# A change to a kernel

A Trainium2 kernel in raw Bass. Each change is traced through the code before it is run; then its result is given, and at the end why.

## The inputs

From the reference program:

~~~python
kernel_name = 'mk_adj_preln_d1_adj_r2_df2ebb'
_drawn_inputs = setup_inputs
def setup_inputs(seed: int=0):
    np.random.seed(seed)
    _w = jnp.asarray
    def _rec_inputs():
        import jax
        import jax.numpy as jnp
        _gk = jax.random.key(seed)
        x = -0.0001538 + 1 * jax.random.normal(jax.random.fold_in(_gk, 1), (32, 256, 384), jnp.float32)
        _a = jax.random.bernoulli(jax.random.fold_in(_gk, 2), 0.0625, (32, 256, 256))
        _a = jnp.logical_or(_a, jnp.eye(256, dtype=bool))
        adj = _a
        return (x, adj)
    x, adj = _rec_inputs()
    def _L0_gnn_setup():
        import jax, jax.numpy as jnp
        import numpy as np
        B, S, H = (4, 1024, 384)
        NUM_HEADS = 6
        HEAD_SIZE = H // NUM_HEADS
        NEG = -9000000000000000.0
        def _heads(x):
            b, s, _ = x.shape
            return x.reshape(b, s, NUM_HEADS, HEAD_SIZE).transpose(0, 2, 1, 3)
        key = jax.random.key(seed)
        ks = jax.random.split(key, 10)
        seq_inputs = jax.random.normal(ks[0], (B, S, H), dtype=jnp.float32)
        gm = jax.random.randint(ks[1], (B, S, S), 0, 2) > 0
        graph_mask = gm | jnp.eye(S, dtype=bool)[None]
        sc = 1.0 / np.sqrt(H)
        Wq = jax.random.normal(ks[2], (H, H), dtype=jnp.float32) * sc
        bq = jnp.zeros((H,), dtype=jnp.float32)
        Wk = jax.random.normal(ks[3], (H, H), dtype=jnp.float32) * sc
        bk = jnp.zeros((H,), dtype=jnp.float32)
        Wv = jax.random.normal(ks[4], (H, H), dtype=jnp.float32) * sc
        bv = jnp.zeros((H,), dtype=jnp.float32)
        Wf = jax.random.normal(ks[5], (H, H), dtype=jnp.float32) * sc
        bf = jnp.zeros((H,), dtype=jnp.float32)
        return {'seq_inputs': seq_inputs, 'Wq': Wq, 'bq': bq, 'Wk': Wk, 'bk': bk, 'Wv': Wv, 'bv': bv, 'Wf': Wf, 'bf': bf, 'graph_mask': graph_mask}
    _L0_gnn_all = _L0_gnn_setup()
    _L0_gnn_in = {k: v for k, v in _L0_gnn_all.items() if k in ('Wq', 'bq', 'Wk', 'bk', 'Wv', 'bv', 'Wf', 'bf')}
    del _L0_gnn_all
    return {'x': x, 'adj': adj, 'L0_gnn_Wq': _L0_gnn_in['Wq'], 'L0_gnn_bq': _L0_gnn_in['bq'], 'L0_gnn_Wk': _L0_gnn_in['Wk'], 'L0_gnn_bk': _L0_gnn_in['bk'], 'L0_gnn_Wv': _L0_gnn_in['Wv'], 'L0_gnn_bv': _L0_gnn_in['bv'], 'L0_gnn_Wf': _L0_gnn_in['Wf'], 'L0_gnn_bf': _L0_gnn_in['bf']}
def setup_inputs(seed=0):
    import zlib
    import numpy as np
    out = dict(_drawn_inputs(seed))
    spreads = {'L0_gnn_bq': (0.0, 0.8),
     'L0_gnn_bk': (0.0, 0.8),
     'L0_gnn_bv': (0.0, 0.1),
     'L0_gnn_bf': (0.0, 0.1)}
    factors = {}
    for name, (base, spread) in spreads.items():
        noise = np.random.default_rng([zlib.crc32(name.encode()), seed]).standard_normal(out[name].shape)
        drawn = base * np.exp(spread * noise) if base else spread * noise
        out[name] = jnp.asarray(drawn.astype(out[name].dtype))
    for name, factor in factors.items():
        out[name] = (out[name] * factor).astype(out[name].dtype)
    return out
~~~

## The kernel

This version passes the check below. Parts that the changes do not touch are left out, as marked.

~~~python
import math
from contextlib import ExitStack
import concourse.bass as bass
from concourse import mybir
F32 = mybir.dt.float32
F16 = mybir.dt.float16
I32 = mybir.dt.int32
# ... lines 8 to 14 stand in the diff
NEG = -9000000000000000.0
H_SCALE = 2.0 ** 10
P_SCALE = 2.0 ** 14
P_RAISE = math.log(P_SCALE)
PE_UNITS = (0, 3)
# ... lines 20 to 27 stand in the diff
    B, S, H = x.shape
    D = H // HEADS
    C = H // P
    QT = S // P
    V1 = D + 1
# ... lines 33 to 35 left out
    assert D * 2 == P and QT == 2 and C == 3 and B % 2 == 0
    ctx = ExitStack()
    with ctx:
        def sb(name, shape, dt):
            return ctx.enter_context(nc.sbuf_tensor(name, shape, dt))
        def bank(name):
            return ctx.enter_context(nc.psum_tensor(name, [P, 512], F32))
        def sem(name):
            return ctx.enter_context(nc.semaphore(name))
        w_raw = sb("w_raw", [P, 4, C, H], F32)
        w_hi = sb("w_hi", [P, 4, C, H], F16)
        w_lo = sb("w_lo", [P, 4, C, H], F16)
        qk_bias = sb("qk_bias", [P, 2, C], F32)
        qk_bias_s = sb("qk_bias_s", [P, 2, C], F32)
        bv_col = sb("bv_col", [P, C], F32)
        bv_wide = sb("bv_wide", [P, C, P], F32)
        bf_row = sb("bf_row", [1, H], F32)
        ones_row = sb("ones_row", [1, P], F32)
        bf_full = sb("bf_full", [P, H], F32)
        zeros = sb("zeros", [P, P], F32)
# ... lines 56 to 68 stand in the diff
        qkv_ratio = sb("qkv_ratio", [P, 3], F32)
        logit_product = sb("logit_product", [P, 2], F32)
        logit_unscale = sb("logit_unscale", [P, 1], F32)
        mask_scale = sb("mask_scale", [P, 1], F32)
        out_unscale = sb("out_unscale", [P, 1], F32)
        x_in = [sb(f"x_in{p}", [P, QT, H], F32) for p in range(RING)]
        adj_in = [sb(f"adj_in{p}", [P, QT, S], adj.dtype) for p in range(2)]
        residual = [sb(f"residual{p}", [P, QT, H], F32) for p in range(RING)]
# ... lines 77 to 82 left out
        normed = sb("normed", [P, QT, H], F32)
# ... lines 84 to 89 left out
        v_lo = [sb(f"v_lo{p}", [P, QT, HEADS, D], F16) for p in range(2)]
# ... lines 91 to 97 left out
        context = [sb(f"context{t}", [P, HEADS, D], F32) for t in range(QT)]
        ct_hi = [sb(f"ct_hi{t}", [P, C, P], F16) for t in range(QT)]
        ct_lo = [sb(f"ct_lo{t}", [P, C, P], F16) for t in range(QT)]
        result = [sb(f"result{t}", [P, H], F32) for t in range(QT)]
        score_bank = [bank("scores0"), bank("scores1")]
        pt_bank = bank("probs_t")
        ctx_bank = bank("ctx")
        ring = [bank(f"ring{n}") for n in range(4)]
        R_HT = ring[0:2]
        R_QK = [ring[0], ring[3], ring[2]]
        R_V = [ring[3], ring[2]]
        R_CT = [ring[1], ring[0]]
        R_OUT = [ring[1], ring[3]]
        ctx_ps = ctx_bank[:, 0:HEADS * V1].rearrange("p (h d) -> p h d", h=HEADS)
        w_in = [sem(f"w_in{n}") for n in range(4)]
        small_in = sem("small_in")
        x_loaded = [sem(f"x_loaded{p}") for p in range(RING)]
        adj_loaded = [sem(f"adj_loaded{p}") for p in range(2)]
        heads_placed = [sem(f"heads_placed{j}") for j in range(C)]
        p_placed = [sem(f"p_placed{u}") for u in range(UNITS)]
        out_stored = [sem(f"out_stored{t}") for t in range(QT)]
        zeros_placed = sem("zeros_placed")
# ... lines 120 to 129 stand in the diff
        bf_ready = sem("bf_ready")
        ones_ready = sem("ones_ready")
        passed = sem("passed")
        moments = sem("moments")
# ... lines 134 to 136 left out
        mask_ready = sem("mask_ready")
# ... lines 138 to 145 left out
        v_ready = sem("v_ready")
        v_hi_ready = sem("v_hi_ready")
        v_lo_ready = sem("v_lo_ready")
# ... lines 149 to 165 left out
        class Batch:
            def __init__(self, i, k):
                self.i, self.k, self.parity, self.slot = i, k, k % 2, k % RING
            def __add__(self, n):
                return Batch(self.i, self.k + n)
            def exists(self):
                return not isinstance(self.i, int) or 0 <= self.k < B
            def index(self):
                return self.i * RING + self.k
            def count(self, per, extra=0):
                assert isinstance(self.i, int) or self.k * per + extra > 0
                return self.i * (RING * per) + (self.k * per + extra)
            def dma_count(self, buffers):
                return self.i * (16 * RING // buffers) + (self.k // buffers + 1) * 16
        def wait(eng, s, value):
            if not isinstance(value, int) or value > 0:
                eng.wait_ge(s, value)
        FIRST_IN_LOOP = 3
        TURNS = (B - 8) // RING
        assert B % RING == 0 and TURNS > 0
# ... lines 186 to 196 stand in the diff
                    cycle(Batch(i, FIRST_IN_LOOP + n))
            for k in range(FIRST_IN_LOOP + RING * TURNS, B + 2):
                cycle(Batch(0, k))
        def nth_dma(u):
# ... lines 201 to 213 left out
        def _(sp):
            def load_x(b):
                sp.dma_start(x_in[b.slot][:], x_v[b.index()]).then_inc(x_loaded[b.slot], 16)
            def load_adj(b):
                sp.dma_start(adj_in[b.parity][:], adj_v[b.index()]).then_inc(adj_loaded[b.parity], 16)
            def store(b, t):
                wait(sp, result_ready, b.count(2, t + 1))
                alone(sp)
                sp.dma_start(out_v[b.index(), t], result[t][:]).then_inc(out_stored[t], 16)
            def place_heads(b, j):
                wait(sp, qk_hi_ready, b.count(C, j + 1))
                wait(sp, qk_lo_ready, b.count(C, j + 1))
                alone(sp)
                for a in range(2):
                    own = slice(D * a, D * a + D)
                    other = slice(D - D * a, 2 * D - D * a)
                    dst, src = heads[b.parity][:, 2 * j + a], split[j]
                    sp.dma_start(dst[own], src[own, 1:4]).then_inc(heads_placed[j], 16)
                    sp.dma_start(dst[other, 0:2], src[own, 0:3:2]).then_inc(heads_placed[j], 16)
            def transpose_probs(b, u):
                if u in PE_UNITS:
                    return
                wait(sp, p_lo_ready, b.count(len(DMA_UNITS), nth_dma(u)))
                alone(sp)
                sp.dma_start_transpose(p_cols[u][:].rearrange("p w a s q -> p (w a s) q"),
# ... lines 239 to 260 stand in the diff
                    place_heads(b, 2)
                if before:
                    transpose_probs(b + -1, 4)
                if (b + -2).exists():
# ... lines 265 to 267 left out
                if here:
                    transpose_probs(b, 0)
                if (b + -2).exists():
                    store(b + -2, 1)
                if here and (b + 4).exists():
                    wait(sp, residual_ready, b.count(2, 2))
                    alone(sp)
                    load_x(b + 4)
                if here:
                    transpose_probs(b, 1)
                if front:
                    place_heads(b + 1, 0)
                if here:
# ... lines 281 to 283 left out
                if (b + 3).exists() and front:
                    wait(sp, mask_ready, (b + 1).count(2, 2))
# ... lines 286 to 290 left out
            for t in range(QT):
                sp.wait_ge(out_stored[t], 16 * (B + 1))
        @block.gpsimd
        def _(pool):
            def normalise(b):
                wait(pool, var_ready, b.count(2, 2))
                pool.tensor_tensor(rstd[:], var_s[:], half[:], ALU.pow).then_inc(rstd_ready, 1)
                pool.wait_ge(rstd_ready, b.count(1, 1))
                wait(pool, ht_ready, b.count(2, 0))
                alone(pool)
                for t in range(QT):
                    pool.tensor_scalar(normed[:, t], x_in[b.slot][:, t], neg_mean[:, t:t + 1],
                                       rstd[:, t:t + 1], ALU.add, ALU.mult).then_inc(norm_ready, 1)
            def make_mask(b):
                wait(pool, adj_loaded[b.parity], b.dma_count(2))
                wait(pool, logits_ready, (b + -1).count(2 * UNITS, 0))
                alone(pool)
                for t in range(QT):
                    pool.tensor_scalar(mask[b.parity][:, t], adj_in[b.parity][:, t], -1.0,
                                       mask_scale[:, 0:1], ALU.add, ALU.mult).then_inc(mask_ready, 1)
            def split_lo(b, j):
                wait(pool, qk_hi_ready, b.count(C, j + 1))
                pool.tensor_tensor(split[j][:, 0:4:3, :], qk32[j][:], split[j][:, 1:3, :],
                                   ALU.subtract).then_inc(qk_lo_ready, 1)
            def add_bias(b):
                wait(pool, x_loaded[b.slot], b.dma_count(RING))
                if (b + -RING).exists():
                    wait(pool, result_ready, (b + -RING).count(2, 2))
                for t in range(QT):
                    pool.tensor_tensor(residual[b.slot][:, t], x_in[b.slot][:, t], bf_full[:],
                                       ALU.add).then_inc(residual_ready, 1)
# ... lines 322 to 327 left out
            pool.memset(ident[:], 0.0).then_inc(pool_const, 1)
            pool.memset(half[:], -0.5).then_inc(pool_const, 1)
            pool.memset(ones_row[:], 1.0).then_inc(pool_const, 1)
            pool.memset(p_raise[:], P_RAISE).then_inc(pool_const, 1)
            pool.wait_ge(pool_const, 4)
# ... lines 333 to 344 stand in the diff
                    normalise(b + 2)
                if here:
                    probs_lo(b, 0)
                if front:
                    make_mask(b + 1)
                if here:
                    probs_lo(b, 1)
                if front:
                    split_lo(b + 1, 0)
                if here:
# ... lines 355 to 364 stand in the diff
                    add_bias(b + 1)
                if here:
                    probs_lo(b, 4)
                if front:
                    split_lo(b + 1, 2)
            cycles(pool, cycle)
        @block.scalar
        def _(act):
            def exps(b, u):
                if u < 3:
                    if (b + -1).exists():
# ... lines 376 to 383 left out
                for a in range(2):
                    act.activation(probs[u % 3][:, a], logits[u % 3][:, a], ACT.Exp,
                                   bias=raised[u % 3][:, a:a + 1], scale=-1.0).then_inc(probs_ready, 1)
            def probs_hi(b, u):
                if u in PE_UNITS:
                    wait(act, pt_ready, b.count(len(PE_UNITS), nth_pe(u)))
                    act.activation(p_cols[u][:, 0].rearrange("p a s q -> p (a s q)"), pt_bank[:],
                                   ACT.Copy).then_inc(pt_hi_ready, 1)
                    return
                wait(act, probs_ready, b.count(2 * UNITS, 2 * u + 2))
                act.activation(p_rows[u][:, 0], probs[u % 3][:], ACT.Copy).then_inc(p_hi_ready, 1)
            def h_hi_part(b):
                for n, (c0, c1, src) in enumerate(((0, 2, R_HT[0]), (2, 3, R_HT[1]))):
                    wait(act, ht_ready, b.count(2, n + 1))
                    act.activation(h_hi[b.parity][:, c0:c1].rearrange("p c s -> p (c s)"),
                                   src[:, 0:(c1 - c0) * S], ACT.Relu).then_inc(h_hi_ready, 1)
            def qk_full(b, j):
                wait(act, qk_ready, b.count(C, j + 1))
                for n in range(2):
                    act.activation(qk32[j][:, n], R_QK[j][:, n * S:(n + 1) * S], ACT.Identity,
                                   bias=qk_bias_s[:, n, j:j + 1], scale=qkv_ratio[:, n:n + 1])\
                       .then_inc(qk32_ready, 1)
            def v_hi_part(b, t):
                wait(act, v_ready, b.count(2, t + 1))
                act.activation(v_hi[b.parity][:, t, :, 0:D], R_V[t][:, 0:H].rearrange("p (h d) -> p h d", d=D),
                               ACT.Copy, scale=qkv_ratio[:, 2:3]).then_inc(v_hi_ready, 1)
            def context_hi(b, t):
                wait(act, ct_ready, b.count(2, t + 1))
                act.activation(ct_hi[t][:].rearrange("p c q -> p (c q)"), R_CT[t][:, 0:H],
                               ACT.Copy).then_inc(ct_hi_ready, 1)
# ... lines 414 to 442 stand in the diff
                    probs_hi(b, 0)
                if front:
                    qk_full(b + 1, 0)
                if here:
# ... lines 447 to 449 left out
                if here:
                    exps(b, 2)
                if front:
                    qk_full(b + 1, 1)
# ... lines 454 to 467 stand in the diff
                    context_hi(b + -1, 1)
                if here:
                    exps(b, 5)
                if front:
                    v_hi_part(b + 1, 0)
            cycles(act, cycle)
        @block.vector
        def _(dve):
            chain = [0]
            def step(*instructions):
                for i in instructions:
                    i.then_inc(dve_chain, 1)
                chain[0] += len(instructions)
                dve.wait_ge(dve_chain, chain[0])
            def mask_and_max(b, u):
                t, j = u // C, u % C
                wait(dve, scores_ready, b.count(UNITS, u + 1))
                if u == 0:
                    wait(dve, mask_ready, b.count(2, 2))
                wait(dve, probs_ready, b.count(2 * UNITS, 2 * u - 4))
                alone(dve)
                for a in range(2):
                    dve.tensor_tensor_reduce(
                        out=logits[u % 3][:, a], in0=score_bank[u % 2][:, a * S:(a + 1) * S],
                        in1=mask[b.parity][:, t], scale=logit_unscale[:, 0:1], scalar=FAR,
                        op0=ALU.add, op1=ALU.min, accum_out=least[u % 3][:, a:a + 1]).then_inc(logits_ready, 1)
# ... lines 494 to 507 left out
            def qk_hi_part(b, j):
                wait(dve, qk32_ready, b.count(2 * C, 2 * j + 2))
                dve.tensor_copy(split[j][:, 1:3], qk32[j][:]).then_inc(qk_hi_ready, 1)
            def v_lo_part(b, t):
                wait(dve, v_hi_ready, b.count(2, t + 1))
                dve.scalar_tensor_tensor(
                    out=v_lo[b.parity][:, t], in0=R_V[t][:, 0:H].rearrange("p (h d) -> p h d", d=D),
                    scalar=qkv_ratio[:, 2:3], in1=v_hi[b.parity][:, t, :, 0:D],
                    op0=ALU.mult, op1=ALU.subtract).then_inc(v_lo_ready, 1)
            def divide(b, t):
                wait(dve, ctx_ready, b.count(UNITS, C * (t + 1)))
                dve.reciprocal(inv_sum[t][:], ctx_ps[:, :, D]).then_inc(inv_ready, 1)
                dve.wait_ge(inv_ready, b.count(2, t + 1))
                dve.tensor_tensor(context[t][:], ctx_ps[:, :, 0:D],
                                  inv_sum[t][:].unsqueeze(2).to_broadcast([P, HEADS, D]),
                                  ALU.mult).then_inc(context_ready, 1)
# ... lines 524 to 528 left out
            def finish(b, t):
# ... lines 530 to 532 left out
                dve.scalar_tensor_tensor(out=result[t][:], in0=R_OUT[t][:, 0:H], scalar=out_unscale[:, 0:1],
                                         in1=residual[b.slot][:, t], op0=ALU.mult,
                                         op1=ALU.add).then_inc(result_ready, 1)
            def layer_stats(b, parts):
                if 0 in parts:
                    wait(dve, x_loaded[b.slot], b.dma_count(RING))
                for t in parts:
                    dve.bn_stats(out=stats[:, t], in_=x_in[b.slot][:, t]).then_inc(moments, 1)
                if 1 not in parts:
                    return
                for t in range(QT):
                    dve.wait_ge(moments, b.count(4, t + 1))
                    alone(dve)
                    dve.bn_aggr(out=mean_var[:, t], in_=stats[:, t]).then_inc(moments, 1)
                dve.wait_ge(moments, b.count(4, 4))
                wait(dve, norm_ready, b.count(2, 0))
                dve.tensor_scalar(var_s[:], mean_var[:, :, 1], EPS, H_SCALE ** -2, ALU.add,
                                  ALU.mult).then_inc(var_ready, 1)
                dve.tensor_scalar(neg_mean[:], mean_var[:, :, 0], -1.0, None,
                                  ALU.mult).then_inc(var_ready, 1)
            def weight_peak(n, out):
# ... lines 554 to 565 stand in the diff
                    out=w_lo[:, n, :, cols], in0=w_raw[:, n, :, cols], scalar=w_scale(n),
                    in1=w_hi[:, n, :, cols], op0=ALU.mult, op1=ALU.subtract).then_inc(w_lo_ready, 1)
# ... lines 568 to 638 stand in the diff
                    qk_hi_part(b + 1, 0)
                if here:
# ... lines 641 to 648 stand in the diff
                    divide(b + -1, 1)
                if front:
# ... lines 651 to 663 stand in the diff
                    layer_stats(b + 3, (1,))
# ... lines 665 to 671 stand in the diff
                    finish(b + -1, 0)
                    context_lo(b + -1, 1)
                if front:
                    v_lo_part(b + 1, 0)
            cycles(dve, cycle)
        @block.tensor
        def _(pe):
            def three(out_ap, a_hi, a_lo, m_hi, m_lo, first, last):
                pe.matmul(out_ap, a_hi, m_hi, start=first, stop=False)
                pe.matmul(out_ap, a_hi, m_lo, start=False, stop=False)
                return pe.matmul(out_ap, a_lo, m_hi, start=False, stop=last)
            def transpose_h(b):
                for t in range(QT):
                    wait(pe, norm_ready, b.count(2, t + 1))
                for n, (c0, c1, dst) in enumerate(((0, 2, R_HT[0]), (2, 3, R_HT[1]))):
                    if (b + -3).exists():
# ... lines 688 to 691 left out
                    for c in range(c0, c1):
                        for t in range(QT):
                            o = (c - c0) * S + t * P
                            mm = pe.transpose(dst[:, o:o + P], normed[:, t, c * P:(c + 1) * P], ident[:])
                    mm.then_inc(ht_ready, 1)
            def project_qk(b, j, parts=(0, 1)):
                if j == 0:
                    wait(pe, h_lo_ready, b.count(2, 2))
                if j == 1 and (b + -3).exists():
                    wait(pe, result_ready, (b + -3).count(2, 2))
                if j == 2 and (b + -1).exists():
# ... lines 703 to 709 stand in the diff
                                   h_hi[b.parity][:, c], h_lo[b.parity][:, c], c == 0, c == C - 1)
                if 1 in parts:
# ... lines 712 to 718 stand in the diff
                for c in chunks:
                    tok = slice(t * P, (t + 1) * P)
                    mm = three(R_V[t][:, 0:H], h_hi[b.parity][:, c, tok], h_lo[b.parity][:, c, tok],
                               w_hi[:, 2, c], w_lo[:, 2, c], c == 0, c == C - 1)
                if C - 1 in chunks:
                    mm.then_inc(v_ready, 1)
            def scores(b, u):
# ... lines 726 to 729 left out
                for a in range(2):
# ... lines 731 to 734 left out
                    mm = pe.matmul(o, q, h[:, 2], start=False, stop=True)
                mm.then_inc(scores_ready, 1)
            def transpose_probs(b, u):
                wait(pe, pt_lo_ready, b.count(len(PE_UNITS), nth_pe(u) - 1))
                for a in range(2):
                    wait(pe, probs_ready, b.count(2 * UNITS, 2 * u + a + 1))
                    for s in range(QT):
                        o = (a * QT + s) * P
                        mm = pe.transpose(pt_bank[:, o:o + P], probs[u % 3][:, a, s * P:(s + 1) * P], ident[:])
                mm.then_inc(pt_ready, 1)
            def apply_probs(b, u):
# ... lines 746 to 750 left out
                if u == 0:
                    wait(pe, v_lo_ready, b.count(2, 2))
                if j == 0:
                    wait(pe, context_ready, b.count(2, t))
                for a in range(2):
                    h = 2 * j + a
                    for s in range(QT):
# ... lines 758 to 760 left out
                        pe.matmul(ctx_ps[:, h, 0:D], hi, vl, start=False, stop=False)
                        mm = pe.matmul(ctx_ps[:, h], lo, vh, start=False, stop=(s == QT - 1))
                mm.then_inc(ctx_ready, 1)
            def transpose_context(b, t):
                wait(pe, context_ready, b.count(2, t + 1))
                if t == 0 and (b + -1).exists():
                    wait(pe, result_ready, (b + -1).count(2, 1))
                if t == 1 and (b + 2).exists():
                    wait(pe, qk32_ready, (b + 2).count(2 * C, 2))
                for c in range(C):
                    mm = pe.transpose(R_CT[t][:, c * P:(c + 1) * P],
                                      context[t][:, 2 * c:2 * c + 2].rearrange("p h d -> p (h d)"), ident[:])
                mm.then_inc(ct_ready, 1)
            def project_out(b, t):
                wait(pe, ct_lo_ready, b.count(2, t + 1))
                if t == 1 and (b + 2).exists():
                    wait(pe, v_lo_ready, (b + 2).count(2, 1))
                for c in range(C):
                    mm = three(R_OUT[t][:, 0:H], ct_hi[t][:, c], ct_lo[t][:, c],
                               w_hi[:, 3, c], w_lo[:, 3, c], c == 0, c == C - 1)
                mm.then_inc(out_ready, 1)
# ... lines 782 to 789 stand in the diff
            pe.wait_ge(w_in[3], 16)
# ... lines 791 to 799 stand in the diff
                    if u < LAG:
                        if before:
                            apply_probs(b + -1, UNITS - LAG + u)
                    elif here:
                        apply_probs(b, u - LAG)
# ... lines 805 to 812 stand in the diff
                if front:
                    project_qk(b + 1, 0)
                attend(2)
                if before:
# ... lines 817 to 822 stand in the diff
                if b.k == 0:
                    pe.wait_ge(bf_ready, 1)
                attend(4)
                if b.k == 1:
                    pe.wait_ge(w_lo_ready, 10)
                if before:
                    project_out(b + -1, 0)
                if front:
                    project_v(b + 1, 0, (0,))
                attend(5)
                if before:
                    transpose_context(b + -1, 1)
                if front:
                    project_v(b + 1, 0, (1, 2))
                    project_v(b + 1, 1)
# ... lines 838 to 856 left out
~~~

## The check

Each version is built for the chip and then run in the instruction-level simulator with its race detector on. The run must end, and the outputs must be finite and agree with the reference within bounds. A version can fail by a data race, a semaphore race, a deadlock, NaN or inf, wrong values, a read of memory that it has not written, or a refusal by the build. The simulator fills memory that was never written with NaN and refuses most reads of bytes that still belong to an earlier tile.

## Change 1, to the kernel above

~~~diff
--- before.py
+++ after.py
@@ -8,7 +8,6 @@
 ALU = mybir.AluOpType
 ACT = mybir.ActivationFunctionType
 AX_X = mybir.AxisListType.X
-ALL_MAX = bass.bass_isa.ReduceOp.max
 P = 128
 HEADS = 6
 EPS = 1e-5
@@ -20,8 +19,10 @@
 TOP = 2.0 ** 14
 LEAST = 2.0 ** -60
 LEAST_QK = 2.0 ** -10
+W_COL = (0, 1, 4)
 EXPONENT = 0x7F800000
 WARM_UPS = 22
+WARM_UPS_MORE = 14
 FAR = 3.0e38
 RING = 4
 def gnn_attention(nc, x, adj, Wq, bq, Wk, bk, Wv, bv, Wf, bf, out):
@@ -56,13 +57,11 @@
         ident = sb("ident", [P, P], F32)
         half = sb("half", [P, QT], F32)
         p_raise = sb("p_raise", [P, 1], F32)
-        qkv_peak = sb("qkv_peak", [P, 6], F32)
-        qkv_peak_all = sb("qkv_peak_all", [P, 6], F32)
+        peak = sb("peak", [P, 6], F32)
+        peak_all = sb("peak_all", [P, 6], F32)
         qkv_bound = sb("qkv_bound", [P, 6], F32)
         qkv_scale = sb("qkv_scale", [P, 6], F32)
         qkv_unscale = sb("qkv_unscale", [P, 6], F32)
-        f_peak = sb("f_peak", [P, 1], F32)
-        f_peak_all = sb("f_peak_all", [P, 1], F32)
         f_bound = sb("f_bound", [P, 1], F32)
         f_scale = sb("f_scale", [P, 1], F32)
         f_unscale = sb("f_unscale", [P, 1], F32)
@@ -120,10 +119,13 @@
         dve_chain = sem("dve_chain")
         pool_const = sem("pool_const")
         peak_ready = sem("peak_ready")
+        peaks_spread = sem("peaks_spread")
         peaks_joined = sem("peaks_joined")
+        pool_chain = sem("pool_chain")
         scales_ready = sem("scales_ready")
         factors_ready = sem("factors_ready")
         wide_ready = sem("wide_ready")
+        table_loaded = sem("table_loaded")
         w_hi_ready = sem("w_hi_ready")
         w_lo_ready = sem("w_lo_ready")
         bias_ps_ready = sem("bias_ps_ready")
@@ -186,11 +188,11 @@
         def pair(j):
             return slice(j * P, (j + 1) * P)
         def w_scale(n):
-            return f_scale[:, 0:1] if n == 3 else qkv_scale[:, n:n + 1]
+            return f_scale[:, 0:1] if n == 3 else qkv_scale[:, W_COL[n]:W_COL[n] + 1]
         def alone(eng):
             eng.sem_inc(passed, 1)
         def cycles(eng, cycle):
-            for k in range(-1, FIRST_IN_LOOP):
+            for k in range(FIRST_IN_LOOP):
                 cycle(Batch(0, k))
             with eng.Fori(0, TURNS) as i:
                 for n in range(RING):
@@ -239,22 +241,19 @@
                                        p_rows[u][:].rearrange("p w a k -> p (w a k)")).then_inc(p_placed[u], 16)
             def load_w(n, W):
                 sp.dma_start(w_raw[:, n], W.rearrange("(c p) n -> p c n", p=P)).then_inc(w_in[n], 16)
-            def load_column(dst, src):
-                sp.dma_start(dst, src.rearrange("(c p) -> p c", p=P),
-                             allow_slow_non_contiguous=True).then_inc(small_in, 16)
             load_x(Batch(0, 0))
             load_w(0, Wq)
             load_w(1, Wk)
-            load_column(qk_bias[:, 0], bq)
-            load_column(qk_bias[:, 1], bk)
-            load_column(bv_col[:], bv)
-            sp.dma_start(bf_row[:], bf.rearrange("(a n) -> a n", a=1)).then_inc(small_in, 16)
             load_w(2, Wv)
             load_w(3, Wf)
             load_adj(Batch(0, 0))
             for k in range(1, RING):
                 load_x(Batch(0, k))
             load_adj(Batch(0, 1))
+            place_heads(Batch(0, 0), 0)
+            place_heads(Batch(0, 0), 1)
+            sp.wait_ge(mask_ready, 2)
+            load_adj(Batch(0, 2))
             def cycle(b):
                 here, before, front = b.exists(), (b + -1).exists(), (b + 1).exists()
                 if here:
@@ -333,12 +332,36 @@
             pool.affine_select(out=ident[:], in_=ident[:], compare_op=ALU.not_equal, fill=1.0, base=0,
                                pattern=[[-1, P]], channel_multiplier=1).then_inc(pool_const, 1)
             normalise(Batch(0, 0))
-            pool.wait_ge(peak_ready, 6)
-            pool.partition_all_reduce(qkv_peak_all[:], qkv_peak[:], P, ALL_MAX).then_inc(peaks_joined, 1)
-            pool.wait_ge(factors_ready, 2)
+            def chained(count):
+                pool.wait_ge(pool_chain, count)
+            pool.wait_ge(small_in, 64)
+            pool.wait_ge(scales_ready, 1)
+            pool.tensor_tensor(qkv_ratio[:, 0:2], qkv_scale[:, 2:4], qkv_unscale[:, 0:2],
+                               ALU.mult).then_inc(pool_chain, 1)
+            pool.tensor_tensor(logit_product[:, 0:1], qkv_unscale[:, 2:3], qkv_unscale[:, 3:4],
+                               ALU.mult).then_inc(pool_chain, 1)
+            pool.tensor_tensor(logit_product[:, 1:2], qkv_scale[:, 2:3], qkv_scale[:, 3:4],
+                               ALU.mult).then_inc(pool_chain, 1)
+            for n in range(2):
+                pool.tensor_scalar(qk_bias_s[:, n], qk_bias[:, n], qkv_scale[:, 2 + n:3 + n], None,
+                                   ALU.mult).then_inc(factors_ready, 1)
+            chained(3)
+            pool.tensor_scalar(qkv_ratio[:, 0:2], qkv_ratio[:, 0:2], 1.0 / H_SCALE, None,
+                               ALU.mult).then_inc(factors_ready, 1)
+            pool.tensor_scalar(logit_unscale[:], logit_product[:, 0:1], -1.0 / D ** 0.5, None,
+                               ALU.mult).then_inc(factors_ready, 1)
+            pool.tensor_scalar(mask_scale[:], logit_product[:, 1:2], -NEG * D ** 0.5, None,
+                               ALU.mult).then_inc(factors_ready, 1)
+            pool.wait_ge(factors_ready, 5)
+            make_mask(Batch(0, 0))
+            split_lo(Batch(0, 0), 0)
+            normalise(Batch(0, 1))
+            split_lo(Batch(0, 0), 1)
+            split_lo(Batch(0, 0), 2)
+            pool.wait_ge(bf_ready, 1)
+            add_bias(Batch(0, 0))
             def cycle(b):
                 here, before, front = b.exists(), (b + -1).exists(), (b + 1).exists()
-                first = b.k == -1
                 if before:
                     probs_lo(b + -1, 5)
                 if (b + 2).exists():
@@ -355,10 +378,6 @@
                     probs_lo(b, 2)
                 if front:
                     split_lo(b + 1, 1)
-                    if first:
-                        pool.wait_ge(peak_ready, 7)
-                        pool.partition_all_reduce(f_peak_all[:], f_peak[:], P, ALL_MAX).then_inc(peaks_joined, 1)
-                        pool.wait_ge(bf_ready, 1)
                 if here:
                     probs_lo(b, 3)
                 if front:
@@ -414,29 +433,44 @@
             def weights_hi(n, cols=slice(0, H)):
                 act.activation(w_hi[:, n, :, cols], w_raw[:, n, :, cols], ACT.Copy,
                                scale=w_scale(n)).then_inc(w_hi_ready, 1)
+            def load_column(dst, src):
+                act.dma_start(dst, src.rearrange("(c p) -> p c", p=P),
+                              allow_slow_non_contiguous=True).then_inc(small_in, 16)
+            load_column(qk_bias[:, 0], bq)
+            load_column(qk_bias[:, 1], bk)
+            load_column(bv_col[:], bv)
+            act.dma_start(bf_row[:], bf.rearrange("(a n) -> a n", a=1)).then_inc(small_in, 16)
             act.wait_ge(dve_chain, 1)
+            act.wait_ge(pool_const, 5)
+            act.activation(bv_wide[:, 0], zeros[:], ACT.Exp).then_inc(table_loaded, 1)
+            act.wait_ge(table_loaded, 1)
+            h_hi_part(Batch(0, 0))
+            act.wait_ge(scales_ready, 1)
+            for j in range(C):
+                for n in range(2):
+                    weights_hi(n, pair(j))
+            act.wait_ge(factors_ready, 5)
+            qk_full(Batch(0, 0), 0)
             act.wait_ge(small_in, 64)
-            act.wait_ge(pool_const, 5)
             for c in range(C):
                 act.activation(bv_wide[:, c], zeros[:], ACT.Identity,
                                bias=bv_col[:, c:c + 1]).then_inc(wide_ready, 1)
-            h_hi_part(Batch(0, 0))
-            act.wait_ge(scales_ready, 1)
-            for j in range(C):
-                if j == C - 1:
-                    weights_hi(2)
-                for n in range(2):
-                    weights_hi(n, pair(j))
-            act.wait_ge(factors_ready, 2)
+            qk_full(Batch(0, 0), 1)
+            qk_full(Batch(0, 0), 2)
+            act.wait_ge(bias_ps_ready, 1)
+            act.activation(bf_full[:], ctx_bank[:, 0:H], ACT.Copy).then_inc(bf_ready, 1)
+            act.wait_ge(scales_ready, 2)
+            weights_hi(2)
             def cycle(b):
                 here, before, front = b.exists(), (b + -1).exists(), (b + 1).exists()
-                first = b.k == -1
                 if before:
                     probs_hi(b + -1, 5)
-                if front and not first:
+                if front:
                     h_hi_part(b + 1)
                 if here:
                     exps(b, 0)
+                if b.k == 0:
+                    v_hi_part(b, 0)
                 if here:
                     v_hi_part(b, 1)
                     exps(b, 1)
@@ -454,14 +488,14 @@
                 if here:
                     probs_hi(b, 2)
                     exps(b, 3)
-                if b.k == 0:
-                    act.wait_ge(scales_ready, 2)
-                    weights_hi(3)
                 if front:
                     qk_full(b + 1, 2)
                 if here:
                     exps(b, 4)
                     probs_hi(b, 3)
+                if b.k == 0:
+                    act.wait_ge(scales_ready, 3)
+                    weights_hi(3)
                 if here:
                     probs_hi(b, 4)
                 if before:
@@ -554,12 +588,18 @@
                 dve.wait_ge(w_in[n], 16)
                 dve.tensor_reduce(out, w_raw[:, n].rearrange("p c n -> p (c n)"), AX_X, ALU.max,
                                   apply_absolute_value=True).then_inc(peak_ready, 1)
-            def powers(bounds, scales, unscales, nth):
-                step(dve.tensor_scalar(bounds[:].bitcast(I32), bounds[:].bitcast(I32), EXPONENT, None,
+            def powers(cols, bounds, scales, unscales, nth):
+                step(dve.tensor_scalar(bounds[:, cols].bitcast(I32), bounds[:, cols].bitcast(I32), EXPONENT, None,
                                        ALU.bitwise_and))
-                step(dve.tensor_scalar(unscales[:], bounds[:], 1.0 / TOP, None, ALU.mult))
-                dve.reciprocal(scales[:], unscales[:]).then_inc(scales_ready, 1)
+                step(dve.tensor_scalar(unscales[:, cols], bounds[:, cols], 1.0 / TOP, None, ALU.mult))
+                dve.reciprocal(scales[:, cols], unscales[:, cols]).then_inc(scales_ready, 1)
                 dve.wait_ge(scales_ready, nth)
+            def join_peaks(spread, cols, nth):
+                dve.wait_ge(peaks_spread, nth)
+                n = cols.stop - cols.start
+                dve.tensor_reduce(peak_all[:, cols], spread[:, 0:n * P].rearrange("p (n q) -> p n q", n=n), AX_X,
+                                  ALU.max).then_inc(peaks_joined, 1)
+                dve.wait_ge(peaks_joined, nth)
             def weights_lo(n, nth, cols=slice(0, H)):
                 dve.wait_ge(w_hi_ready, nth)
                 dve.scalar_tensor_tensor(
@@ -568,71 +608,64 @@
             for t in range(QT):
                 dve.sem_inc(out_stored[t], 16)
             step(dve.memset(zeros[:], 0.0))
-            dve.memset(qkv_peak[:, 5:6], 0.0).then_inc(peak_ready, 1)
             for p in range(2):
                 dve.memset(v_hi[p][:, :, :, D:V1], 1.0).then_inc(ones_ready, 1)
                 for a in range(2):
                     other = slice(D - D * a, 2 * D - D * a)
                     dve.memset(heads[p][other, a:HEADS:2, 2], 0.0).then_inc(zeros_placed, 1)
             layer_stats(Batch(0, 0), (0, 1))
-            weight_peak(0, qkv_peak[:, 0:1])
-            weight_peak(1, qkv_peak[:, 1:2])
+            weight_peak(0, peak[:, 0:1])
+            weight_peak(1, peak[:, 1:2])
             dve.wait_ge(small_in, 64)
             for n in range(2):
-                dve.tensor_reduce(qkv_peak[:, 3 + n:4 + n], qk_bias[:, n], AX_X, ALU.max,
+                dve.tensor_reduce(peak[:, 2 + n:3 + n], qk_bias[:, n], AX_X, ALU.max,
                                   apply_absolute_value=True).then_inc(peak_ready, 1)
-            weight_peak(2, qkv_peak[:, 2:3])
+            join_peaks(pt_bank, slice(0, 4), 1)
+            step(dve.tensor_scalar(qkv_bound[:, 0:2], peak_all[:, 0:2], LEAST, None, ALU.max),
+                 dve.scalar_tensor_tensor(out=qkv_bound[:, 2:4], in0=peak_all[:, 0:2], scalar=float(H),
+                                          in1=peak_all[:, 2:4], op0=ALU.mult, op1=ALU.add))
+            step(dve.tensor_scalar(qkv_bound[:, 2:4], qkv_bound[:, 2:4], LEAST_QK, None, ALU.max))
+            powers(slice(0, 4), qkv_bound, qkv_scale, qkv_unscale, 1)
             h_lo_part(Batch(0, 0))
-            dve.wait_ge(peaks_joined, 1)
-            step(dve.tensor_scalar(qkv_bound[:, 0:3], qkv_peak_all[:, 0:3], LEAST, None, ALU.max),
-                 dve.scalar_tensor_tensor(out=qkv_bound[:, 3:6], in0=qkv_peak_all[:, 0:3], scalar=float(H),
-                                          in1=qkv_peak_all[:, 3:6], op0=ALU.mult, op1=ALU.add))
-            step(dve.tensor_scalar(qkv_bound[:, 3:5], qkv_bound[:, 3:5], LEAST_QK, None, ALU.max),
-                 dve.tensor_scalar(qkv_bound[:, 5:6], qkv_bound[:, 5:6], LEAST, None, ALU.max))
-            powers(qkv_bound, qkv_scale, qkv_unscale, 1)
-            weights_lo(0, 1, pair(0))
-            weights_lo(1, 2, pair(0))
-            step(dve.scalar_tensor_tensor(out=qkv_ratio[:], in0=qkv_scale[:, 3:6], scalar=1.0 / H_SCALE,
-                                          in1=qkv_unscale[:, 0:3], op0=ALU.mult, op1=ALU.mult),
-                 dve.tensor_tensor(logit_product[:, 0:1], qkv_unscale[:, 3:4], qkv_unscale[:, 4:5], ALU.mult),
-                 dve.tensor_tensor(logit_product[:, 1:2], qkv_scale[:, 3:4], qkv_scale[:, 4:5], ALU.mult),
-                 dve.tensor_scalar(qk_bias_s[:, 0], qk_bias[:, 0], qkv_scale[:, 3:4], None, ALU.mult),
-                 dve.tensor_scalar(qk_bias_s[:, 1], qk_bias[:, 1], qkv_scale[:, 4:5], None, ALU.mult))
-            dve.tensor_scalar(logit_unscale[:], logit_product[:, 0:1], -1.0 / D ** 0.5, None,
-                              ALU.mult).then_inc(factors_ready, 1)
-            dve.tensor_scalar(mask_scale[:], logit_product[:, 1:2], -NEG * D ** 0.5, None,
-                              ALU.mult).then_inc(factors_ready, 1)
-            dve.wait_ge(factors_ready, 2)
+            for j in range(C):
+                for n in range(2):
+                    weights_lo(n, 2 * j + n + 1, pair(j))
+            qk_hi_part(Batch(0, 0), 0)
+            layer_stats(Batch(0, 1), (0, 1))
+            qk_hi_part(Batch(0, 0), 1)
+            weight_peak(2, peak[:, 4:5])
+            qk_hi_part(Batch(0, 0), 2)
+            join_peaks(pt_bank, slice(4, 5), 2)
+            step(dve.tensor_scalar(qkv_bound[:, 4:5], peak_all[:, 4:5], LEAST, None, ALU.max),
+                 dve.tensor_scalar(qkv_bound[:, 5:6], peak_all[:, 4:5], float(H), LEAST, ALU.mult, ALU.max))
+            powers(slice(4, 6), qkv_bound, qkv_scale, qkv_unscale, 2)
+            step(dve.scalar_tensor_tensor(out=qkv_ratio[:, 2:3], in0=qkv_scale[:, 5:6], scalar=1.0 / H_SCALE,
+                                          in1=qkv_unscale[:, 4:5], op0=ALU.mult, op1=ALU.mult))
+            weights_lo(2, 7)
             def scale_output():
-                dve.wait_ge(peaks_joined, 2)
-                step(dve.tensor_scalar(f_bound[:], f_peak_all[:], LEAST, None, ALU.max))
-                powers(f_bound, f_scale, f_unscale, 2)
+                join_peaks(ring[1], slice(5, 6), 3)
+                step(dve.tensor_scalar(f_bound[:], peak_all[:, 5:6], LEAST, None, ALU.max))
+                powers(slice(0, 1), f_bound, f_scale, f_unscale, 3)
                 step(dve.tensor_tensor(out_unscale[:], qkv_unscale[:, 5:6], f_unscale[:], ALU.mult))
             def cycle(b):
                 here, before, front = b.exists(), (b + -1).exists(), (b + 1).exists()
-                first = b.k == -1
                 if here:
                     mask_and_max(b, 0)
                 if before:
                     divide(b + -1, 0)
-                if front and not first:
+                if front:
                     h_lo_part(b + 1)
-                if first:
-                    weights_lo(0, 3, pair(1))
-                    weights_lo(1, 4, pair(1))
-                    weights_lo(2, 5)
                 if here:
                     mask_and_max(b, 1)
+                if b.k == 0:
+                    v_lo_part(b, 0)
+                if here:
                     v_lo_part(b, 1)
                 if (b + -2).exists():
                     finish(b + -2, 1)
-                if first:
-                    weights_lo(0, 6, pair(2))
-                    weights_lo(1, 7, pair(2))
-                    dve.wait_ge(bias_ps_ready, 1)
-                    dve.tensor_copy(bf_full[:], ctx_bank[:, 0:H]).then_inc(bf_ready, 1)
                 if b.k == 0:
-                    scale_output()
+                    weight_peak(3, peak[:, 5:6])
+                    layer_stats(b + 2, (0, 1))
                 if here:
                     mask_and_max(b, 2)
                 if front:
@@ -641,8 +674,6 @@
                     probs_lo(b, 0)
                 if before:
                     context_lo(b + -1, 0)
-                if first:
-                    layer_stats(b + 2, (0, 1))
                 if here:
                     mask_and_max(b, 3)
                 if before:
@@ -651,13 +682,10 @@
                     qk_hi_part(b + 1, 1)
                 if (b + 3).exists():
                     layer_stats(b + 3, (0,))
-                if first:
-                    weight_peak(3, f_peak[:])
+                if b.k == 0:
+                    scale_output()
                 if here:
                     mask_and_max(b, 4)
-                if b.k == 0:
-                    weights_lo(3, 8, pair(0))
-                    weights_lo(3, 8, pair(1))
                 if front:
                     qk_hi_part(b + 1, 2)
                 if (b + 3).exists():
@@ -665,7 +693,7 @@
                 if here:
                     mask_and_max(b, 5)
                 if b.k == 0:
-                    weights_lo(3, 8, pair(2))
+                    weights_lo(3, 8)
                 if here:
                     probs_lo(b, 3)
                 if before:
@@ -703,7 +731,7 @@
                     wait(pe, v_lo_ready, (b + -1).count(2, 2))
                 for n in parts:
                     if not (b + -1).exists():
-                        pe.wait_ge(w_lo_ready, 2 * j + n + (2 if j == C - 1 else 1))
+                        pe.wait_ge(w_lo_ready, 2 * j + n + 1)
                     for c in range(C):
                         col = pair(j)
                         mm = three(R_QK[j][:, n * S:(n + 1) * S], w_hi[:, n, c, col], w_lo[:, n, c, col],
@@ -712,7 +740,7 @@
                     mm.then_inc(qk_ready, 1)
             def project_v(b, t, chunks=range(C)):
                 if not (b + -1).exists():
-                    pe.wait_ge(w_lo_ready, 5)
+                    pe.wait_ge(w_lo_ready, 7)
                     pe.wait_ge(ones_ready, 2)
                 if 0 in chunks:
                     wait(pe, qk32_ready, b.count(2 * C, 4 + 2 * t))
@@ -782,8 +810,19 @@
             pe.wait_ge(dve_chain, 1)
             for _ in range(WARM_UPS):
                 pe.matmul(ring[2][:, 0:P], zeros[:], zeros[:], start=True, stop=True)
+            def spread_peaks(bank, cols):
+                for n in range(cols.start, cols.stop):
+                    o = (n - cols.start) * P
+                    mm = pe.transpose(bank[:, o:o + P], peak[:, n:n + 1].to_broadcast([P, P]), ident[:])
+                mm.then_inc(peaks_spread, 1)
             pe.wait_ge(pool_const, 5)
             transpose_h(Batch(0, 0))
+            pe.wait_ge(peak_ready, 4)
+            spread_peaks(pt_bank, slice(0, 4))
+            for _ in range(WARM_UPS_MORE):
+                pe.matmul(ring[2][:, 0:P], zeros[:], zeros[:], start=True, stop=True)
+            for j in range(C):
+                project_qk(Batch(0, 0), j)
             pe.wait_ge(small_in, 64)
             pe.matmul(ctx_bank[:, 0:H], ones_row[:], bf_row[:], start=True, stop=False)
             pe.wait_ge(wide_ready, C)
@@ -791,9 +830,11 @@
             for c in range(C):
                 mm = pe.matmul(ctx_bank[:, 0:H], bv_wide[:, c], w_raw[:, 3, c], start=False, stop=(c == C - 1))
             mm.then_inc(bias_ps_ready, 1)
+            pe.wait_ge(peak_ready, 5)
+            pe.wait_ge(peaks_joined, 1)
+            spread_peaks(pt_bank, slice(4, 5))
             def cycle(b):
                 here, before, front = b.exists(), (b + -1).exists(), (b + 1).exists()
-                first = b.k == -1
                 def attend(u):
                     if here:
                         scores(b, u)
@@ -805,8 +846,11 @@
                     if here and u - 1 in PE_UNITS:
                         transpose_probs(b, u - 1)
                 attend(0)
-                if front and not first:
+                if front:
                     transpose_h(b + 1)
+                if b.k == 0:
+                    project_v(b, 0)
+                    project_v(b, 1)
                 if (b + -2).exists():
                     project_out(b + -2, 1)
                 attend(1)
@@ -817,6 +861,9 @@
                     transpose_context(b + -1, 0)
                 if front:
                     project_qk(b + 1, 1)
+                if b.k == 0:
+                    pe.wait_ge(peak_ready, 6)
+                    spread_peaks(ring[1], slice(5, 6))
                 attend(3)
                 if front:
                     project_qk(b + 1, 2)
~~~

### Trace

1. Hunks in order.
 - Constants: `ALL_MAX` goes; `W_COL`, `WARM_UPS_MORE` arrive.
 - Buffers: `peak`, `peak_all` [P, 6] replace the qkv and f peaks. New semaphores are `peaks_spread`, `pool_chain`, `table_loaded`.
 - `w_scale` reindexes; `cycles` starts at k=0 instead of -1.
 - SP: small loads leave; `place_heads(0,0)`, `(0,1)` and `load_adj(Batch(0, 2))` are hoisted.
 - Pool: all-reduces go; factors, mask 0, splits, `normalise(1)`, `add_bias(0)` enter the prologue.
 - ACT: small loads, table load, `qk_full` and the `bf_full` copy enter the prologue, where `weights_hi` is reordered; `v_hi_part(0,0)` and `weights_hi(3)` sit in cycle 0.
 - DVE: `powers` by column, `join_peaks` from PSUM, new order of `weights_lo`, `v_lo_part(0,0)` in cycle 0.
 - PE: `w_lo_ready` thresholds change; `spread_peaks` uses `pt_bank` and `ring[1]`; `project_v(0,·)` moves to cycle 0.

2. Peaks. DVE raises `peak_ready` for Q, K and two biases (4), V (5), F (6). PE waits 4, 5, 6 before the three spreads, so columns 0:4, 4 and 5 are written before being read. The transpose of a column broadcast to [P, P] puts all 128 partition peaks in every row, four such blocks filling 512 columns, one bank. `join_peaks` waits `peaks_spread` 1, 2, 3 and is the only reader. Complete columns 0 to 5 of `peak_all` are produced.

3. Does the second spread overwrite the first while DVE reads it? `pe.wait_ge(peaks_joined, 1)` stands before it. The next writer of `pt_bank` is `transpose_probs(0, 0)`, behind `probs_ready`; its exponentials take the logits of `mask_and_max(0, 0)`, issued after DVE has waited for join 2. The lines of `exps` that wait are left out, but its operands come from that DVE step. No overlap found.

4. Does `spread_peaks(ring[1], ...)` destroy h of batch 1? `project_qk(1, 0)` on PE has already waited `h_lo_ready` 4, after which neither half is read. Join 3 precedes `mask_and_max(0, 4)` on DVE, with a wait on its completion. The score-bank waits that carry this to cycle 1 are in left-out lines of `scores`.

5. Factors. Pool does three `pool_chain` increments, `factors_ready` gets 2 from biases, and after the wait for 3 it gets 3 from the rest: 5. ACT and Pool wait for 5. Column 2 of `qkv_ratio` is written by DVE in a `step` before `weights_lo(2, 7)`, and `project_v` waits for `w_lo_ready` 7, so `v_hi_part` reads it later. `small_in` receives 4 × 16 = 64 and every wait asks for 64, the full count that the Trainium skill ("DMA: Bandwidth & Descriptors") requires for landed data.

6. Prologue progress. PE spreads 0:4, DVE joins and computes scales (`scales_ready` 1), ACT makes six `w_hi` pieces, DVE six `w_lo` pieces, PE projects. ACT emits `qk_full(0,0)`, then `bv_wide`, then parts 1 and 2. PE finishes all projections before waiting `wide_ready` 3, and ACT needs only projections 1 and 2 before `bias_ps_ready`. DVE interleaves `qk_hi_part` with stats; `layer_stats(1)` needs `norm_ready` 2, given by `normalise(0)`. Pool's `split_lo` follows `qk_hi_ready`. No cycle here.

7. `scales_ready` counts: 1, 2, and 3 for `f_scale`. ACT waits 1, 2, 3 respectively before `weights_hi` of Q and K, V, and F. `w_hi_ready` becomes 6, 7, 8. `weights_lo` waits use 1 to 6, 7, and `weights_lo(3, 8)`. These agree.

8. Now `w_lo_ready`. Each `weights_lo` ends with `.then_inc(w_lo_ready, 1)`. Before the change: Q and K pair 0 gave 2, pair 1 gave 2, V 1, pair 2 gave 2, making 7; F in three pieces made 10. After: `for j in range(C)` with `for n in range(2)` gives 6; `weights_lo(2, 7)` makes 7; `weights_lo(3, 8)`, now one call over all columns, makes 8. Its argument 8 is a `w_hi_ready` threshold, not a number of increments.

9. Who waits? `project_qk` now asks 2j+n+1, from 1 to 6, in writing order; `project_v` asks 7. Then in the PE cycle stands, with no diff line on it:
 `if b.k == 1: pe.wait_ge(w_lo_ready, 10)`.
 Could another increment reach 10? The old calls summed to exactly 10 in a passing program, leaving no room for a required increment elsewhere, and all prologue and cycle calls of DVE stand in the diff. No printed added line increments it otherwise. `cycles` runs `for k in range(FIRST_IN_LOOP)`, k = 0, 1, 2, so Batch(0, 1) executes the wait. The semaphore stops at 8.

10. Consequence in cycle 1: PE halts after `attend(4)`, before `project_out(0, 0)`. `out_ready` never rises, `finish(0, 0)` never runs, no output tile is stored, and SP remains behind `result_ready`. The middle trips of the loop and the last cycles are never entered by PE.

11. Another place: `ring[3]` in cycle 0. `project_v(0, 0)` fills it; DVE reads it in `v_lo_part(0, 0)`, now after `mask_and_max(0, 1)`. `project_qk(1, 1)` writes `ring[3]` after `attend(2)`. Its printed waits are for batch -2 (absent); the `v_lo_ready` wait belongs to j == 2. `project_qk(1, 0)` waits only for `h_lo_ready`, which DVE gives earlier. A wait on `v_lo_ready` exists in `apply_probs` u == 0, but `LAG` and lines of `scores` are left out, so whether it precedes cannot be settled. The Trainium skill ("PSUM — Partial Sum Buffer") makes an overlap in one bank and quadrant an error. This remains a possible race, depending on unseen lines.

12. Weighing: the ring[3] question is possible and earlier in program order, but not established. The threshold of 10 against a final value of 8 is certain on every schedule. The run is expected to stop with PE waiting on `w_lo_ready` in the cycle of batch 1.

Verdict before the run: it deadlocks (chance of passing: 3 in 100).

### Result

The version failed with a data race.

~~~text
PsumBankConflict: PSUM bank conflict (core 0): PE WRITE(ring3) and the earlier Activation READ(ring3) both use PSUM bank 7, partitions 0-31, and nothing orders them: the earlier instruction is Activation instruction #30 and engine PE is only synchronized with Activation instructions through #29.
Prior Instruction I-1293 : ACT Activation wait:S[v_ready]>=1 out=[dt.float16@v_hi0_set:[[780, 128], [65, 6], [1, 64]]] in=[dt.float32@ring3_set:[[512, 128], [1, 384]], 0, dt.float32@qkv_ratio_set+2:[[3, 128], [1, 1]], 0] func=ActivationFunctionType.Copy  update:S[v_hi_ready]++1
Current Instruction I-3808 :  PE Matmult out=[dt.float32@ring3_set:[[512, 128], [1, 256]]] in=[dt.float16@h_hi1_set:[[768, 128], [1, 256]], dt.float16@w_hi_set+128:[[4608, 128], [1, 128]]] start_tensor_calc=True stop_tensor_calc=False tile_size=(128, 128) tile_position=(0, 0) 
~~~

## Trying a fix

Step 11 names this fault: the PE write of ring3, bank 7, is `project_qk` (1, 1), and Activation #30 is `v_hi_part(b, 0)` for batch 0, unordered past #29. PE needs `v_lo_ready` 1 there. The stale threshold 10 of steps 8 to 10 must become 8.

~~~diff
--- before.py
+++ after.py
@@ -726,4 +726,6 @@
                 if j == 0:
                     wait(pe, h_lo_ready, b.count(2, 2))
+                if j == 1 and b.k == 1:
+                    pe.wait_ge(v_lo_ready, 1)
                 if j == 1 and (b + -3).exists():
                     wait(pe, result_ready, (b + -3).count(2, 2))
@@ -872,5 +874,5 @@
                 attend(4)
                 if b.k == 1:
-                    pe.wait_ge(w_lo_ready, 10)
+                    pe.wait_ge(w_lo_ready, 8)
                 if before:
                     project_out(b + -1, 0)
~~~

`v_lo_part(0, 0)` reads ring3 after `v_hi_ready` 1, so its count covers both readers. It needs only scores 0 and 1 and the projection, all issued by PE before the new wait, so no cycle arises. `b.k == 1` occurs only in the unrolled start. Threshold 8 equals the six Q and K pieces plus V and F. The remaining risk is another overlap that hangs on left-out waits, such as those of `scores` guarding ring1; it looks smaller than the chance of a pass. Chance of passing: 83 in 100.

The patched version passed the check.

The run confirms the two waits together; the patched version was not run on a chip, and neither hunk was tested alone. The patch cures the fault. Once, in cycle 0, it holds `project_qk(1, 1)` and all that stands behind it in the queue of PE until `v_lo_part(0, 0)` has ended. The forecast's "needs only scores 0 and 1 and the projection" is false: ACT first runs `h_hi_part(b + 1)`, which needs `transpose_h(1)`, also issued by PE before the wait.

## Why change 1 failed

Two engines need ordering per PSUM bank and quadrant, by the message and the Trainium skill ("PSUM — Partial Sum Buffer"). Before the change, both readers of `R_V[0]` for batch 0 stood at the end of cycle -1, ahead of `exps(0, 0)` and `mask_and_max(0, 0)`. The wait of `transpose_probs(0, 0)` on `probs_ready`, before `project_qk(1, 1)`, therefore covered the ACT read. It covered the DVE read through the wait of `exps` on the logits, whose lines are left out. By that page a chip raises `PSUM_COLLISION` and reads go wrong if they overlap, so the fault is real; not run.

The second fault's rule: a wait for at least a count above the final total never passes.

The trace in hindsight. Step 11 found the bank but called the race only possible, because `LAG` and lines of `scores` are left out. The printed code bounds `LAG`. From batch 1 on, `apply_probs(b, 0)` waits `context_ready` for `b.count(2, t)`, which needs `divide(b + -1, 1)`. DVE issues that after `mask_and_max(b, 3)`, which needs `scores(b, 3)` in `attend(3)`. So `LAG` is at least 3, and the `v_lo_ready` wait at u == 0 comes after `project_qk(1, 1)`. The printed code does not settle what the left-out lines of `scores` wait for; the message shows that none of them orders the ACT read before the PE write.

Step 11 also named only the DVE reader and missed `v_hi_part(0, 0)` on ACT. Tracing what `transpose_probs(0, 0)` proves about ACT would have shown that it covers the exponentials of unit 0 but not that read, which ACT issues after them.

Step 12 therefore ranked a cycle 1 stall above a cycle 0 conflict. Steps 8 to 10 count correctly: eight increments against `pe.wait_ge(w_lo_ready, 10)`. The patched version waits for 8, so it lacks this second fault; the stall itself was not run.

To carry over. When a change moves PSUM readers later in an engine's queue, recheck the next writer of each shared bank: a wait that covered the readers by queue order may no longer do so. Check the first batches separately, since waits on earlier batches vanish there. An unprinted lag may still be bounded by the waits that the printed code must satisfy.
